# A change to a kernel

A Trainium2 kernel in Tile for eight cores. Each change is traced through the code before it is run; then its result is given, and at the end why.

## The reference

~~~python
import numpy as np
import jax
import jax.numpy as jnp
def _softmax(x, axis=-1):
    return jax.nn.softmax(x, axis=axis)
def _gelu(x):
    return jax.nn.gelu(x, approximate=True)
def _silu(x):
    return jax.nn.silu(x)
def _sigmoid(x):
    return jax.nn.sigmoid(x)
def _layernorm(x, axis=-1, eps=1e-05):
    m = jnp.mean(x, axis=axis, keepdims=True)
    v = jnp.var(x, axis=axis, keepdims=True)
    return (x - m) / jnp.sqrt(v + eps)
def _scatter_add(tgt, idx, src, axis=0):
    return tgt.at[idx].add(src)
def _segment_sum(src, seg, n):
    return jax.ops.segment_sum(src, seg, n)
kernel_name = 'mk_seq_postln_d1_jaxref_r8_7f47a7'
def setup_float32(seed: int=0):
    np.random.seed(seed)
    _w = jnp.asarray
    def _L0_attn_setup():
        import jax, jax.numpy as jnp
        import numpy as np
        import math
        D_MODEL, HEADS, KQ = (128, 16, 64)
        B, S = (4, 256)
        key = jax.random.key(0)
        k0, k1, k2, k3, k4 = jax.random.split(key, 5)
        scale = D_MODEL ** (-0.5)
        return {'x_BSE': jax.random.normal(k0, (B, S, D_MODEL), dtype=jnp.float32), 'w_q': jax.random.normal(k1, (D_MODEL, HEADS, KQ), dtype=jnp.float32) * scale, 'w_k': jax.random.normal(k2, (D_MODEL, HEADS, KQ), dtype=jnp.float32) * scale, 'w_v': jax.random.normal(k3, (D_MODEL, HEADS, KQ), dtype=jnp.float32) * scale, 'w_o': jax.random.normal(k4, (D_MODEL, HEADS, KQ), dtype=jnp.float32) * scale}
    _L0_attn_in = _L0_attn_setup()
    def _L0_ffn_setup():
        import jax, jax.numpy as jnp
        import numpy as np
        D_MODEL = 128
        EXPANSION = 4
        D_HIDDEN = D_MODEL * EXPANSION
        NUM_STAGES = int(np.log2(D_HIDDEN))
        def butterfly(y, weights, dim):
            lead = y.shape[:-1]
            for stage in range(weights.shape[0]):
                s = 2 ** stage
                nb = dim // (2 * s)
                yr = y.reshape(*lead, nb, 2, s)
                a = yr[..., 0, :]
                b = yr[..., 1, :]
                w = weights[stage].reshape(nb, s, 2, 2)
                na = w[..., 0, 0] * a + w[..., 0, 1] * b
                nb2 = w[..., 1, 0] * a + w[..., 1, 1] * b
                y = jnp.stack([na, nb2], axis=-2).reshape(*lead, dim)
            return y
        key = jax.random.key(0)
        ks = jax.random.split(key, 6)
        B, S = (4, 256)
        x = jax.random.normal(ks[0], (B, S, D_MODEL), jnp.float32)
        W_exp = jax.random.normal(ks[1], (D_MODEL, D_HIDDEN), jnp.float32) * 0.02
        b_exp = jnp.zeros((D_HIDDEN,), jnp.float32)
        up_weights = jax.random.normal(ks[2], (NUM_STAGES, D_HIDDEN // 2, 2, 2), jnp.float32) * 0.02
        up_bias = jnp.zeros((D_HIDDEN,), jnp.float32)
        down_weights = jax.random.normal(ks[3], (NUM_STAGES, D_HIDDEN // 2, 2, 2), jnp.float32) * 0.02
        W_con = jax.random.normal(ks[4], (D_HIDDEN, D_MODEL), jnp.float32) * 0.02
        b_con = jnp.zeros((D_MODEL,), jnp.float32)
        down_bias = jnp.zeros((D_MODEL,), jnp.float32)
        return dict(x=x, W_exp=W_exp, b_exp=b_exp, up_weights=up_weights, up_bias=up_bias, down_weights=down_weights, W_con=W_con, b_con=b_con, down_bias=down_bias)
    _L0_ffn_in = _L0_ffn_setup()
    _d = {'L0_attn_x_BSE': _L0_attn_in['x_BSE'], 'L0_attn_w_q': _L0_attn_in['w_q'], 'L0_attn_w_k': _L0_attn_in['w_k'], 'L0_attn_w_v': _L0_attn_in['w_v'], 'L0_attn_w_o': _L0_attn_in['w_o'], 'L0_ffn_W_exp': _L0_ffn_in['W_exp'], 'L0_ffn_b_exp': _L0_ffn_in['b_exp'], 'L0_ffn_up_weights': _L0_ffn_in['up_weights'], 'L0_ffn_up_bias': _L0_ffn_in['up_bias'], 'L0_ffn_down_weights': _L0_ffn_in['down_weights'], 'L0_ffn_W_con': _L0_ffn_in['W_con'], 'L0_ffn_b_con': _L0_ffn_in['b_con'], 'L0_ffn_down_bias': _L0_ffn_in['down_bias']}
    _x0 = _d['L0_attn_x_BSE']
    _d['L0_attn_x_BSE'] = jax.random.normal(jax.random.fold_in(jax.random.key(0), 1), (4, 1024, 128), dtype=_x0.dtype)
    del _x0
    return _d
def reference_float32(L0_attn_x_BSE, L0_attn_w_q, L0_attn_w_k, L0_attn_w_v, L0_attn_w_o, L0_ffn_W_exp, L0_ffn_b_exp, L0_ffn_up_weights, L0_ffn_up_bias, L0_ffn_down_weights, L0_ffn_W_con, L0_ffn_b_con, L0_ffn_down_bias):
    def _L0_attn_ref(x_BSE, w_q, w_k, w_v, w_o):
        import jax, jax.numpy as jnp
        import numpy as np
        import math
        D_MODEL, HEADS, KQ = (128, 16, 64)
        B, S = (4, 256)
        q_BSHK = jnp.einsum('BSE,EHK->BSHK', x_BSE, w_q)
        k_BMHK = jnp.einsum('BSE,EHK->BSHK', x_BSE, w_k)
        v_BMHK = jnp.einsum('BSE,EHK->BSHK', x_BSE, w_v)
        Kq = q_BSHK.shape[-1]
        logits_BSHM = jnp.einsum('BSHK,BMHK->BSHM', q_BSHK, k_BMHK) / math.sqrt(Kq)
        Sdim = logits_BSHM.shape[1]
        qpos = jnp.arange(Sdim)[:, None]
        mpos = jnp.arange(Sdim)[None, :]
        mask = jnp.where(qpos >= mpos, 0.0, -jnp.inf)[None, :, None, :]
        probs_BSHM = jax.nn.softmax(logits_BSHM + mask, axis=3)
        out_BSHK = jnp.einsum('BSHM,BMHK->BSHK', probs_BSHM, v_BMHK)
        return jnp.einsum('BSHK,EHK->BSE', out_BSHK, w_o)
    def _L0_ffn_ref(x, W_exp, b_exp, up_weights, up_bias, down_weights, W_con, b_con, down_bias):
        import jax, jax.numpy as jnp
        import numpy as np
        D_MODEL = 128
        EXPANSION = 4
        D_HIDDEN = D_MODEL * EXPANSION
        NUM_STAGES = int(np.log2(D_HIDDEN))
        def butterfly(y, weights, dim):
            lead = y.shape[:-1]
            for stage in range(weights.shape[0]):
                s = 2 ** stage
                nb = dim // (2 * s)
                yr = y.reshape(*lead, nb, 2, s)
                a = yr[..., 0, :]
                b = yr[..., 1, :]
                w = weights[stage].reshape(nb, s, 2, 2)
                na = w[..., 0, 0] * a + w[..., 0, 1] * b
                nb2 = w[..., 1, 0] * a + w[..., 1, 1] * b
                y = jnp.stack([na, nb2], axis=-2).reshape(*lead, dim)
            return y
        h = jnp.einsum('bsd,dh->bsh', x, W_exp) + b_exp
        h = butterfly(h, up_weights, D_HIDDEN)
        h = jax.nn.gelu(h + up_bias, approximate=False)
        h = butterfly(h, down_weights, D_HIDDEN)
        y = jnp.einsum('bsh,hd->bsd', h, W_con) + b_con
        return y + down_bias
    x = L0_attn_x_BSE
    x = _layernorm(x + _L0_attn_ref(x, L0_attn_w_q, L0_attn_w_k, L0_attn_w_v, L0_attn_w_o), axis=-1)
    x = _layernorm(x + _L0_ffn_ref(x, L0_ffn_W_exp, L0_ffn_b_exp, L0_ffn_up_weights, L0_ffn_up_bias, L0_ffn_down_weights, L0_ffn_W_con, L0_ffn_b_con, L0_ffn_down_bias), axis=-1)
    return x
_drawn_inputs = setup_float32
def setup_float32(seed=0):
    import zlib
    import numpy as np
    out = dict(_drawn_inputs(seed))
    spreads = {'L0_ffn_b_exp': (0.0, 0.1),
     'L0_ffn_up_bias': (0.0, 0.1),
     'L0_ffn_b_con': (0.0, 0.1),
     'L0_ffn_down_bias': (0.0, 0.1)}
    factors = {}
    for name, (base, spread) in spreads.items():
        noise = np.random.default_rng([zlib.crc32(name.encode()), seed]).standard_normal(out[name].shape)
        drawn = base * np.exp(spread * noise) if base else spread * noise
        out[name] = jnp.asarray(drawn.astype(out[name].dtype))
    for name, factor in factors.items():
        out[name] = (out[name] * factor).astype(out[name].dtype)
    return out
def setup_inputs():
    return {k: jnp.asarray(v).astype(jnp.bfloat16) for k, v in setup_float32(0).items()}
def reference(**inputs):
    out = reference_float32(**{k: v.astype(jnp.float32) for k, v in inputs.items()})
    return jax.tree.map(lambda v: v.astype(jnp.bfloat16), out)
~~~

## The kernel

This version passes the check below.

~~~python
from contextlib import ExitStack
import concourse.bass as bass
from concourse import mybir
from concourse.masks import make_identity
BF = mybir.dt.bfloat16
F32 = mybir.dt.float32
I32 = mybir.dt.int32
ALU = mybir.AluOpType
ACT = mybir.ActivationFunctionType
AX = mybir.AxisListType
PSUM = bass.MemoryType.PSUM
EPS = 1e-5
RG = [list(range(8))]
def input_shard_spec():
    return {
        "L0_attn_x_BSE": (("core_a", "core_b"), None, None),
        "L0_attn_w_q": (None, "hbm", None),
        "L0_attn_w_k": (None, "hbm", None),
        "L0_attn_w_v": (None, "hbm", None),
        "L0_attn_w_o": (None, "hbm", None),
    }
def kernel(tc, ins, outs):
    nc = tc.nc
    out = outs[0]
    x = ins["L0_attn_x_BSE"]
    with ExitStack() as es:
        cst = es.enter_context(tc.tile_pool(name="cst", bufs=1))
        wrk = es.enter_context(tc.tile_pool(name="wrk", bufs=3))
        ptp = es.enter_context(tc.tile_pool(name="ptp", bufs=6))
        sps = es.enter_context(tc.tile_pool(name="sps", bufs=2, space=PSUM))
        ops = es.enter_context(tc.tile_pool(name="ops", bufs=2, space=PSUM))
        mps = es.enter_context(tc.tile_pool(name="mps", bufs=2, space=PSUM))
        def misc(name="misc", dt=F32):
            return mps.tile([128, 512] if dt == F32 else [128, 1024], dt, name=name, tag="misc")
        ident = cst.tile([128, 128], BF, name="ident")
        make_identity(nc, ident[:])
        xk = cst.tile([128, 8, 128], BF, name="xk")
        wq = cst.tile([128, 512], BF, name="wq")
        wk = cst.tile([128, 512], BF, name="wk")
        wv = cst.tile([128, 512], BF, name="wv")
        wo = cst.tile([128, 512], BF, name="wo")
        def load_heads(eng, dst, key):
            eng.dma_start(out=dst[:], in_=ins[key][:, :, :].rearrange("e h k -> e (h k)"))
        nc.sync.dma_start(out=xk[:, 0:2, :], in_=x[0, 0:256, :].rearrange("(j p) d -> p j d", p=128))
        load_heads(nc.scalar, wk, "L0_attn_w_k")
        load_heads(nc.sync, wq, "L0_attn_w_q")
        load_heads(nc.scalar, wv, "L0_attn_w_v")
        nc.sync.dma_start(out=xk[:, 2:8, :], in_=x[0, 256:1024, :].rearrange("(j p) d -> p j d", p=128))
        load_heads(nc.sync, wo, "L0_attn_w_o")
        pid = nc.partition_id()
        par = pid % 2
        chunk = pid // 2
        other = chunk * 2 + (1 - par)
        nc.scalar.preload_act_table(ACT.Exp)
        wz = cst.tile([128, 128], BF, name="wz")
        nc.vector.memset(wz[:], 0.0)
        va = cst.tile([128, 8, 8, 65], BF, name="va")
        nc.gpsimd.memset(va[:, :, :, 64:65], 1.0)
        bw = [ins["L0_ffn_up_weights"], ins["L0_ffn_down_weights"]]
        wst = [cst.tile([128, 2, 2 ** s * 4], BF, name=f"wst{s}") for s in range(7)]
        for s in range(7):
            r = 2 ** s
            n = 64 // r
            for side in range(2):
                src = bw[side][s, bass.ds(chunk * 64, 64), :, :].rearrange("(n w) a b -> n (w a b)", w=r)
                nc.sync.dma_start(out=wst[s][:, side, :], in_=src.unsqueeze(1).to_broadcast([n, 2 * r, 4 * r]))
        w7 = cst.tile([128, 2, 2, 4], BF, name="w7")
        w8 = cst.tile([128, 2, 2, 4], BF, name="w8")
        for side in range(2):
            nc.sync.dma_start(out=w7[:, side, :, :], in_=bw[side][7, :, :, :].rearrange("(n p) a b -> p n (a b)", p=128))
            nc.sync.dma_start(out=w8[:, side, :, :], in_=bw[side][8, :, :, :].rearrange("(n p) a b -> p n (a b)", p=128))
        wexp = cst.tile([128, 128], BF, name="wexp")
        nc.sync.dma_start(out=wexp[:], in_=ins["L0_ffn_W_exp"][:, bass.ds(chunk * 128, 128)])
        wcon = cst.tile([128, 4, 128], BF, name="wcon")
        nc.sync.dma_start(out=wcon[:], in_=ins["L0_ffn_W_con"][:, :].rearrange("(c p) d -> p c d", p=128))
        bexp = cst.tile([128, 1], BF, name="bexp")
        upb = cst.tile([128, 4], BF, name="upb")
        brow = cst.tile([2, 128], BF, name="brow")
        with nc.allow_non_contiguous_dma(reason="small bias columns"):
            nc.sync.dma_start(out=bexp[:], in_=ins["L0_ffn_b_exp"][bass.ds(chunk * 128, 128)].rearrange("(p o) -> p o", o=1))
            nc.sync.dma_start(out=upb[:], in_=ins["L0_ffn_up_bias"][:].rearrange("(c p) -> p c", p=128))
        nc.sync.dma_start(out=brow[0:1, :], in_=ins["L0_ffn_b_con"][:].rearrange("(o d) -> o d", o=1))
        nc.sync.dma_start(out=brow[1:2, :], in_=ins["L0_ffn_down_bias"][:].rearrange("(o d) -> o d", o=1))
        hident = cst.tile([128, 128], BF, name="hident")
        nc.gpsimd.tensor_scalar(out=hident[:], in0=ident[:], scalar1=0.5, scalar2=None, op0=ALU.mult)
        nhalf = cst.tile([128, 4], F32, name="nhalf")
        nc.gpsimd.memset(nhalf[:], -0.5)
        ones2 = cst.tile([2, 128], BF, name="ones2")
        nc.gpsimd.memset(ones2[:], 1.0)
        xT = cst.tile([128, 1024], BF, name="xT")
        qT = cst.tile([128, 4, 1024], BF, name="qT")
        kT = cst.tile([128, 4, 1024], BF, name="kT")
        def evac(eng, dst, src):
            if eng == "a":
                nc.scalar.copy(dst, src)
            else:
                nc.vector.tensor_copy(dst, src)
        def proj_x(t, eng):
            ps = misc("xtp", BF)
            for b in range(2):
                nc.tensor.transpose(ps[:, b * 128:(b + 1) * 128], xk[:, 2 * t + b, :], ident[:])
            evac(eng, xT[:, 256 * t:256 * t + 256], ps[:, 0:256])
        def proj_qk(t, w, dst, hp0, n, eng):
            ps = misc("qkp")
            for i in range(n):
                hp = hp0 + i
                nc.tensor.matmul(ps[:, i * 256:(i + 1) * 256], lhsT=w[:, hp * 128:(hp + 1) * 128], rhs=xT[:, 256 * t:256 * t + 256], start=True, stop=True)
            evac(eng, dst[:, hp0:hp0 + n, 256 * t:256 * t + 256], ps[:, 0:n * 256].rearrange("p (n q) -> p n q", n=n))
        def proj_v(j, eng):
            ps = misc("vp")
            nc.tensor.matmul(ps[:], lhsT=xT[:, j * 128:(j + 1) * 128], rhs=wv[:], start=True, stop=True)
            evac(eng, va[:, j, :, 0:64], ps[:].rearrange("p (h k) -> p h k", h=8))
        woT = cst.tile([128, 4, 128], BF, name="woT")
        def proj_wo():
            ps = misc("wop", BF)
            for c in range(4):
                nc.tensor.transpose(ps[:, c * 128:(c + 1) * 128], wo[:, c * 128:(c + 1) * 128], ident[:])
            nc.vector.tensor_copy(woT[:].rearrange("p a b -> p (a b)"), ps[:, 0:512])
        def projections(t):
            e = "v"
            return [
                lambda: proj_x(t, e),
                lambda: proj_qk(t, wq, qT, 0, 2, e),
                lambda: proj_qk(t, wk, kT, 0, 2, e),
                lambda: proj_v(2 * t, e),
                lambda: proj_v(2 * t + 1, e),
                lambda: proj_qk(t, wq, qT, 2, 2, e),
                lambda: proj_qk(t, wk, kT, 2, 2, e),
            ]
        class Unit:
            pass
        units = []
        for t in range(4):
            for hp in range(4):
                order = list(range(t))
                order.insert(0 if t == 1 and hp == 3 else min(t, 1), None)
                for k, jp in enumerate(order):
                    u = Unit()
                    u.t, u.hp, u.jp = t, hp, jp
                    u.diag = jp is None
                    u.first = k == 0
                    u.last = k == t
                    units.append(u)
        def s_mm(u):
            t, hp = u.t, u.hp
            ps = sps.tile([128, 2, 512], F32, name="s", tag="s")
            p = ptp.tile([128, 2, 512], BF, name="pt", tag="pt")
            def mm(dst, hh, j, q0, n):
                r0 = hh * 64
                nc.tensor.matmul(dst, lhsT=kT[r0:r0 + 64, hp, j * 128:(j + 1) * 128], rhs=qT[r0:r0 + 64, hp, q0:q0 + n], start=True, stop=True, skip_group_check=True)
            if u.diag:
                for hh in range(2):
                    mm(ps[:, hh, 0:256], hh, 2 * t, 256 * t, 256)
                for hh in range(2):
                    mm(ps[:, hh, 256:384], hh, 2 * t + 1, 256 * t + 128, 128)
                nc.scalar.activation(p[:, :, 0:384], ps[:, :, 0:384], ACT.Exp, scale=0.125)
                pm = p[:].rearrange("p h (b q) -> p h b q", q=128)[:, :, 0::2, :]
                nc.gpsimd.affine_select(out=pm, in_=pm, pattern=[[0, 2], [0, 2], [1, 128]], compare_op=ALU.is_ge, fill=0.0, base=0, channel_multiplier=-1)
            else:
                for b in range(2):
                    for hh in range(2):
                        mm(ps[:, hh, b * 256:(b + 1) * 256], hh, 2 * u.jp + b, 256 * t, 256)
                nc.scalar.activation(p[:], ps[:], ACT.Exp, scale=0.125)
            u.p = p
        rall = [cst.tile([128, 4, 2, 2], F32, name=f"rall{t}") for t in range(4)]
        ot = [cst.tile([128, 4, 256], BF, name=f"ot{t}") for t in range(2)]
        obox = {}
        def av_mm(u):
            t, hp = u.t, u.hp
            if u.first:
                obox[(t, hp)] = ops.tile([128, 2, 2, 65], F32, name="o", tag="o")
            o = obox[(t, hp)]
            blocks = []
            for hh in range(2):
                if u.diag:
                    blocks += [(0, hh, 2 * t, 0), (1, hh, 2 * t, 128), (1, hh, 2 * t + 1, 256)]
                else:
                    blocks += [(qt, hh, 2 * u.jp + b, b * 256 + qt * 128) for b in range(2) for qt in range(2)]
            for i, (qt, hh, j, c0) in enumerate(blocks):
                nc.tensor.matmul(o[:, qt, hh, :], lhsT=u.p[:, hh, c0:c0 + 128], rhs=va[:, j, 2 * hp + hh, :], start=(u.first and i == 0), stop=u.last, skip_group_check=True)
            if u.last:
                r = rall[t][:, hp, :, :]
                nc.vector.reciprocal(r, o[:, :, :, 64])
                on = wrk.tile([128, 2, 2, 64], BF, name="on", tag="on")
                nc.vector.tensor_tensor(out=on[:], in0=o[:, :, :, 0:64], in1=r.unsqueeze(3).to_broadcast([128, 2, 2, 64]), op=ALU.mult)
                u.on = on
        def o_transpose(u):
            ps = misc("otp", BF)
            for qt in range(2):
                nc.tensor.transpose(ps[:, qt * 128:(qt + 1) * 128], u.on[:, qt, :, :].rearrange("p h k -> p (h k)"), ident[:])
            nc.vector.tensor_copy(ot[u.t % 2][:, u.hp, :], ps[:, 0:256])
        ysend = [cst.tile([128, 130], BF, name=f"ysend{t}") for t in range(4)]
        yrecv = [cst.tile([128, 8, 130], BF, name=f"yrecv{t}") for t in range(4)]
        yown = [cst.tile([128, 128], F32, name=f"yown{t}") for t in range(4)]
        pre = [cst.tile([128, 128], F32, name=f"pre{t}") for t in range(4)]
        x1T = cst.tile([128, 512], BF, name="x1T")
        of = [cst.tile([128, 128], BF, name=f"of{t}") for t in range(4)]
        for t in range(4):
            nc.gpsimd.memset(ysend[t][:, 128:130], 0.0)
        fm = cst.tile([128, 4], BF, name="fm")
        onec = cst.tile([128, 1], BF, name="onec")
        nc.gpsimd.memset(onec[:], 1.0)
        wsend = cst.tile([128, 260], BF, name="wsend")
        nc.gpsimd.memset(wsend[:], 0.0)
        wall = cst.tile([128, 8, 260], BF, name="wall")
        every = [cst.tile([128, 8, 128], BF, name=f"every{t}") for t in range(4)]
        def ln_stats(srcs):
            n = len(srcs)
            st = wrk.tile([128, n, 6], F32, name="st", tag=f"st{n}")
            mv = wrk.tile([128, n, 2], F32, name="mv", tag=f"mv{n}")
            rs = wrk.tile([128, n], F32, name="rs", tag=f"rs{n}")
            for i in range(n):
                nc.vector.bn_stats(out=st[:, i, :], in_=srcs[i])
            for i in range(n):
                nc.vector.bn_aggr(out=mv[:, i, :], in_=st[:, i, :])
            ve = wrk.tile([128, n], F32, name="ve", tag=f"ve{n}")
            nc.vector.tensor_scalar_add(ve[:], mv[:, :, 1], EPS)
            nc.gpsimd.tensor_tensor(rs[:], ve[:], nhalf[:, 0:n], op=ALU.pow)
            return srcs, mv, rs
        def ln_apply(a, dsts):
            srcs, mv, rs = a
            for i in range(len(srcs)):
                nc.vector.tensor_scalar(out=dsts[i], in0=srcs[i], scalar1=mv[:, i, 0:1], scalar2=rs[:, i:i + 1], op0=ALU.subtract, op1=ALU.mult)
        with tc.collective(replica_groups=RG, shared_outs=[wall[:]] + [b[:] for b in yrecv] + [e[:] for e in every], sems=9) as cc:
            def bcast(dst, src, k):
                inc = cc.remote_dma_broadcast_einops(dst[:], src[:], remote_sem=cc.sems[k], repeat="R p f -> S p R f")
                cc.wait_inc(cc.sems[k], inc, acquire=[dst[:]])
            def y_mm(y, t, hp):
                for qt in range(2):
                    yq = y[:, qt * 128:(qt + 1) * 128]
                    if hp is None:
                        lh = xT[:, 256 * t:256 * t + 256].rearrange("p (q two) -> p two q", two=2)[:, qt, :]
                        nc.tensor.matmul(yq, lhsT=lh, rhs=hident[:], start=(qt == 0), stop=False, skip_group_check=True)
                    else:
                        lh = ot[t % 2][:, hp, :].rearrange("p (q two) -> p two q", two=2)[:, qt, :]
                        nc.tensor.matmul(yq, lhsT=lh, rhs=woT[:, hp, :], start=False, stop=(hp == 3), skip_group_check=True)
            def finish_t(t):
                y = misc("y")
                y_mm(y, t, None)
                for hp in range(4):
                    y_mm(y, t, hp)
                flags_t(t)
                send_t(t, y)
                nc.vector.tensor_copy(yown[t][:], y[:, bass.ds(par * 128, 128)])
            def flags_t(t):
                rf = rall[t][:].rearrange("p a b c -> p (a b c)")
                g1 = wrk.tile([128, 16], F32, name="g1", tag="g1")
                g2 = wrk.tile([128, 16], F32, name="g2", tag="g2")
                nc.vector.tensor_scalar(out=g1[:], in0=rf, scalar1=1e-30, scalar2=None, op0=ALU.is_ge)
                nc.vector.scalar_tensor_tensor(out=g2[:], in0=rf, scalar=1e30, in1=g1[:], op0=ALU.is_le, op1=ALU.mult)
                nc.vector.tensor_reduce(out=ysend[t][:, 128:129], in_=g2[:], axis=AX.X, op=ALU.min)
            def send_t(t, y):
                nc.vector.tensor_copy(ysend[t][:, 0:128], y[:, bass.ds((1 - par) * 128, 128)])
                bcast(yrecv[t], ysend[t], t)
            def recv_t(t):
                nc.vector.tensor_tensor(out=pre[t][:], in0=yown[t][:], in1=yrecv[t][:, bass.ds(other, 1), 0:128].rearrange("p o d -> p (o d)"), op=ALU.add)
                nc.vector.tensor_reduce(out=fm[:, t:t + 1], in_=yrecv[t][:, :, 128], axis=AX.X, op=ALU.min)
            n1 = {}
            def norm1_stats(t):
                n1[t] = ln_stats([pre[t][:]])
            def norm1_apply(t):
                x1b = wrk.tile([128, 128], BF, name="x1b", tag="x1b")
                ln_apply(n1[t], [x1b[:]])
                n1[t] = x1b
            def norm1_tr(t):
                ps = misc("x1p", BF)
                nc.tensor.transpose(ps[:, 0:128], n1[t][:], ident[:])
                nc.vector.tensor_copy(x1T[:, t * 128:(t + 1) * 128], ps[:, 0:128])
            kk = cst.tile([128, 2, 2, 2, 2, 2], F32, name="kk")
            prep = {}
            def ffn_prep_pool():
                eng = nc.gpsimd
                m1 = cst.tile([128, 7], F32, name="m1")
                m0 = cst.tile([128, 7], F32, name="m0")
                idx = cst.tile([128, 1], I32, name="idx")
                nc.gpsimd.iota(idx[:], pattern=[[0, 1]], base=0, channel_multiplier=1)
                ib = cst.tile([128, 7], I32, name="ib")
                for s in range(7):
                    nc.vector.tensor_scalar(out=ib[:, s:s + 1], in0=idx[:], scalar1=s, scalar2=1, op0=ALU.logical_shift_right, op1=ALU.bitwise_and)
                nc.vector.tensor_copy(m1[:], ib[:])
                nc.vector.tensor_scalar(out=m0[:], in0=m1[:], scalar1=-1.0, scalar2=1.0, op0=ALU.mult, op1=ALU.add)
                yield
                tcur = None
                for s in range(7):
                    r = 2 ** s
                    w4 = wst[s][:].rearrange("p a (w o i) -> p a o w i", o=2, i=2)
                    sel = cst.tile([128, 2, 2, r], F32, name=f"sel{s}")
                    sel1 = cst.tile([128, 2, 2, r], F32, name=f"selb{s}")
                    eng.tensor_scalar(out=sel[:], in0=w4[:, :, :, :, 0], scalar1=m0[:, s:s + 1], scalar2=None, op0=ALU.mult)
                    if s > 4:
                        yield
                    eng.tensor_scalar(out=sel1[:], in0=w4[:, :, :, :, 1], scalar1=m1[:, s:s + 1], scalar2=None, op0=ALU.mult)
                    if s > 2:
                        yield
                    eng.tensor_tensor(sel[:], sel[:], sel1[:], op=ALU.add)
                    if s > 5:
                        yield
                    if tcur is None:
                        tcur = sel[:].rearrange("p a o w -> p a (o w)")
                    else:
                        tn = cst.tile([128, 2, 2, r], BF if s == 6 else F32, name=f"tn{s}")
                        for o in range(2):
                            eng.tensor_tensor(tn[:, :, o, :], tcur, sel[:, :, o, :], op=ALU.mult)
                        tcur = tn[:].rearrange("p a o w -> p a (o w)")
                    yield
                prep["M"] = tcur
            wet = cst.tile([128, 129], BF, name="wet")
            kc = cst.tile([128, 4], F32, name="kc")
            xa = cst.tile([128, 128], F32, name="xa")
            xb = cst.tile([128, 128], BF, name="xb")
            mT = cst.tile([128, 128], BF, name="mT")
            def ffn_kk():
                for side in range(2):
                    for o8 in range(2):
                        a7 = w7[:, side, :, :].rearrange("p i8 (o7 i7) -> p o7 i8 i7", o7=2)
                        a8 = w8[:, side, :, o8 * 2:o8 * 2 + 2].unsqueeze(3).to_broadcast([128, 2, 2, 2])
                        nc.vector.tensor_tensor(out=kk[:, side, o8, :, :, :], in0=a7, in1=a8, op=ALU.mult)
                kv = kk[:].rearrange("p a b c d e -> p a (b c) (d e)")
                nc.vector.tensor_copy(kc[:].unsqueeze(2), kv[:, 1, :, bass.ds(chunk, 1)])
            def ffn_wet():
                ps = misc("wet", BF)
                nc.tensor.transpose(ps[:, 0:128], wexp[:], ident[:])
                nc.vector.tensor_copy(wet[:, 0:128], ps[:, 0:128])
                nc.vector.tensor_copy(wet[:, 128:129], bexp[:])
            def ffn_x(co):
                if co == 0:
                    nc.vector.tensor_scalar(out=xa[:], in0=wcon[:, 0, :], scalar1=kc[:, 0:1], scalar2=None, op0=ALU.mult)
                else:
                    dst = xb if co == 3 else xa
                    nc.vector.scalar_tensor_tensor(out=dst[:], in0=wcon[:, co, :], scalar=kc[:, co:co + 1], in1=xa[:], op0=ALU.mult, op1=ALU.add)
            def ffn_mT():
                ps = misc("mTp", BF)
                nc.tensor.transpose(ps[:, 0:128], prep["M"][:, 1, :], ident[:])
                nc.vector.tensor_copy(mT[:], ps[:, 0:128])
            def ffn_prep_send():
                ps = misc("yp")
                nc.tensor.matmul(ps[:, 0:129], lhsT=prep["M"][:, 0, :], rhs=wet[:], start=True, stop=True, skip_group_check=True)
                nc.tensor.matmul(ps[:, 130:258], lhsT=mT[:], rhs=xb[:], start=True, stop=True, skip_group_check=True)
                nc.vector.tensor_copy(wsend[:, 0:129], ps[:, 0:129])
                nc.vector.tensor_copy(wsend[:, 130:258], ps[:, 130:258])
                bcast(wall, wsend, 4)
            wup = cst.tile([128, 512], BF, name="wup")
            bup = cst.tile([128, 4], F32, name="bup")
            dg = cst.tile([128, 16, 128], BF, name="dg")
            def ffn_prep_dg(co):
                kv = kk[:].rearrange("p a b c d e -> p a (b c) (d e)")
                for ci in range(4):
                    nc.vector.tensor_scalar(out=dg[:, co * 4 + ci, :], in0=ident[:], scalar1=kv[:, 0, co, ci:ci + 1], scalar2=None, op0=ALU.mult)
            def ffn_prep_all():
                kv = kk[:].rearrange("p a b c d e -> p a (b c) (d e)")
                wpair = wall[:].rearrange("p (c two) f -> p c two f", two=2)[:, :, 0, :]
                ps = misc("wupp")
                for co in range(4):
                    for ci in range(4):
                        nc.tensor.matmul(ps[:, co * 128:(co + 1) * 128], lhsT=wall[:, 2 * ci, 0:128], rhs=dg[:, co * 4 + ci, :], start=(ci == 0), stop=(ci == 3))
                nc.vector.tensor_copy(wup[:], ps[:])
                tb = cst.tile([128, 4, 4], F32, name="tb")
                nc.vector.tensor_tensor(out=tb[:], in0=kv[:, 0, :, :], in1=wpair[:, :, 128].unsqueeze(1).to_broadcast([128, 4, 4]), op=ALU.mult)
                tb2 = cst.tile([128, 4], F32, name="tb2")
                nc.vector.reduce_sum(out=tb2[:], in_=tb[:], axis=AX.X)
                nc.vector.tensor_tensor(out=bup[:], in0=tb2[:], in1=upb[:], op=ALU.add)
            def up(b0, b1, ps_list, x1):
                for b in range(b0, b1):
                    nc.tensor.matmul(ps_list[b - b0], lhsT=wup[:, b * 128:(b + 1) * 128], rhs=x1, start=True, stop=True, skip_group_check=True)
            def gelu(g, ps_list):
                for b in range(4):
                    nc.scalar.activation(g[:, b, :], ps_list[b], ACT.Gelu, bias=bup[:, b:b + 1])
            def down(z, g, i, t):
                nc.tensor.matmul(z, lhsT=ones2[:], rhs=brow[:], start=True, stop=False, skip_group_check=True)
                nc.tensor.matmul(z, lhsT=x1T[:, t * 128:(t + 1) * 128], rhs=ident[:], start=False, stop=False, skip_group_check=True)
                for b in range(4):
                    nc.tensor.matmul(z, lhsT=g[:, b, i * 128:(i + 1) * 128], rhs=wall[:, 2 * b, 130:258], start=False, stop=(b == 3), skip_group_check=True)
            def ship(ts):
                for t in ts:
                    bcast(every[t], of[t], 5 + t)
                for t in ts:
                    ov = out[:, :, :].rearrange("b (t p two) d -> t p b (two d)", t=4, two=2)
                    nc.sync.dma_start(out=ov[t], in_=every[t][:].rearrange("p (b two) d -> p b (two d)", two=2))
            events = {}
            def later(step, *fs):
                events.setdefault(step, []).extend(fs)
            def warm(n):
                for _ in range(n):
                    nc.tensor.matmul(wps[:, 0, 0:128], lhsT=wz[:], rhs=wz[:], start=True, stop=True, skip_group_check=True)
            LAG = 3
            ENG = {mybir.EngineType.PE, mybir.EngineType.Activation, mybir.EngineType.DVE, mybir.EngineType.Pool}
            with tc.manual_schedule(engines=ENG):
                wps = sps.tile([128, 2, 512], F32, name="s", tag="s")
                warm(16)
                proj_x(0, "v")
                warm(4)
                proj_qk(0, wk, kT, 0, 1, "v")
                proj_qk(0, wq, qT, 0, 1, "a")
                warm(4)
                A, V = "a", "v"
                later(0, lambda: proj_qk(0, wq, qT, 1, 1, A), lambda: proj_qk(0, wk, kT, 1, 1, V), lambda: proj_v(0, V))
                later(1, lambda: proj_qk(0, wq, qT, 2, 2, A), lambda: proj_qk(0, wk, kT, 2, 2, V), lambda: proj_v(1, V))
                later(2, lambda: proj_x(1, V))
                later(3, lambda: proj_qk(1, wq, qT, 0, 2, A), lambda: proj_qk(1, wk, kT, 0, 2, V))
                later(4, lambda: proj_v(2, V))
                later(5, lambda: proj_v(3, A), lambda: proj_qk(1, wq, qT, 2, 2, V))
                later(6, lambda: proj_qk(1, wk, kT, 2, 2, A))
                later(7, proj_wo)
                later(8, lambda: proj_x(2, V))
                later(9, lambda: proj_qk(2, wq, qT, 0, 2, A))
                later(10, lambda: proj_qk(2, wk, kT, 0, 2, V))
                later(11, lambda: proj_v(4, A))
                later(12, lambda: proj_v(5, V))
                later(14, lambda: proj_qk(2, wq, qT, 2, 2, V))
                later(15, lambda: proj_qk(2, wk, kT, 2, 2, V))
                later(17, lambda: proj_x(3, V))
                later(18, lambda: proj_qk(3, wq, qT, 0, 2, V))
                later(19, lambda: proj_qk(3, wk, kT, 0, 2, V))
                later(20, lambda: proj_v(6, V))
                later(21, lambda: proj_v(7, V))
                later(23, lambda: proj_qk(3, wq, qT, 2, 2, V))
                later(25, lambda: proj_qk(3, wk, kT, 2, 2, V))
                gen = ffn_prep_pool()
                for k in range(24):
                    later(1 + k, lambda: next(gen, None))
                later(16, ffn_kk)
                later(18, ffn_wet)
                for co in range(4):
                    later(19 + co, lambda co=co: ffn_x(co))
                later(25, ffn_mT)
                later(27, ffn_prep_send)
                for co in range(4):
                    later(28 + co, lambda co=co: ffn_prep_dg(co))
                later(34, ffn_prep_all)
                stage_last = {0: 3, 1: 11, 2: 23, 3: 39}
                for t in range(3):
                    f = stage_last[t] + LAG + 2
                    later(f, lambda t=t: finish_t(t))
                    later(f + 5, lambda t=t: recv_t(t), lambda t=t: norm1_stats(t))
                    later(f + 7, lambda t=t: norm1_apply(t))
                    later(f + 8, lambda t=t: norm1_tr(t))
                for i in range(len(units)):
                    s_mm(units[i])
                    if i >= LAG:
                        av_mm(units[i - LAG])
                    for f in events.pop(i, []):
                        f()
                    if i >= LAG + 1 and units[i - LAG - 1].last:
                        o_transpose(units[i - LAG - 1])
                assert not events, sorted(events)
                g012 = cst.tile([128, 4, 384], BF, name="g012")
                g3 = cst.tile([128, 4, 128], BF, name="g3")
                n = len(units)
                av_mm(units[n - 3])
                s1 = sps.tile([128, 2, 512], F32, name="s", tag="s")
                nc.scalar.preload_act_table(ACT.Gelu)
                up(0, 2, [s1[:, 0, 0:384], s1[:, 1, 0:384]], x1T[:, 0:384])
                av_mm(units[n - 2])
                y = misc("y")
                y_mm(y, 3, None)
                for hp in range(3):
                    y_mm(y, 3, hp)
                av_mm(units[n - 1])
                s2 = sps.tile([128, 2, 512], F32, name="s", tag="s")
                up(2, 4, [s2[:, 0, 0:384], s2[:, 1, 0:384]], x1T[:, 0:384])
                gelu(g012, [s1[:, 0, 0:384], s1[:, 1, 0:384], s2[:, 0, 0:384], s2[:, 1, 0:384]])
                o_transpose(units[n - 1])
                flags_t(3)
                y_mm(y, 3, 3)
                send_t(3, y)
                nc.scalar.copy(yown[3][:], y[:, bass.ds(par * 128, 128)])
                recv_t(3)
                norm1_stats(3)
            with tc.manual_schedule(engines=ENG):
                s3 = sps.tile([128, 2, 512], F32, name="s", tag="s")
                z = misc("z")
                norm1_apply(3)
                down(z[:, 0:128], g012, 0, 0)
                norm1_tr(3)
                down(z[:, 128:256], g012, 1, 1)
                p3 = [s3[:, b // 2, (b % 2) * 128:(b % 2) * 128 + 128] for b in range(4)]
                up(0, 4, p3, x1T[:, 384:512])
                gelu(g3, p3)
                down(z[:, 256:384], g012, 2, 2)
                a2 = ln_stats([z[:, t * 128:(t + 1) * 128] for t in range(3)])
                z3 = misc("z")
                down(z3[:, 0:128], g3, 0, 3)
                ln_apply(a2, [of[t][:] for t in range(3)])
                a3 = ln_stats([z3[:, 0:128]])
                ship([0, 1, 2])
                ln_apply(a3, [of[3][:]])
                ship([3])
~~~

## The check

Each version is built for the chip and then run in the instruction-level simulator with its race detector on. The run must end, and the outputs must be finite and agree with the reference within bounds. A version can fail by a data race, a semaphore race, a deadlock, NaN or inf, wrong values, a read of memory that it has not written, or a refusal by the build. The simulator fills memory that was never written with NaN and refuses most reads of bytes that still belong to an earlier tile. Tile gives a tile its slot at its first write; tiles of one tag take their slots in the order in which the code first writes them, while other ready work may be reordered; a deadlock over slots is found when the kernel is built. The race detector takes semaphore waits and drains, with what follows from them, as order. Queue order serves between TensorE's matmuls and transposes, except in the row-tile case below; on another engine it does not order a compute instruction's write after an earlier compute instruction's read, whatever the distance. It also counts as data races, when nothing orders them, two engines on one PSUM bank and 32-partition quadrant, reads included; two matmuls from different row tiles of one tiling mode into one bank and quadrant; and two Pool instructions in which different Q7 cores both read or both write the same 16 partitions, the cores being counted from each operand's start partition. A wait on an engine's compute instruction covers its earlier compute instructions. Most reads of SBUF or PSUM bytes last written under another tensor's name are refused, padding included.

## Change 1, to the kernel above

~~~diff
--- before.py
+++ after.py
@@ -31,7 +31,10 @@
         ops = es.enter_context(tc.tile_pool(name="ops", bufs=2, space=PSUM))
         mps = es.enter_context(tc.tile_pool(name="mps", bufs=2, space=PSUM))
         def misc(name="misc", dt=F32):
-            return mps.tile([128, 512] if dt == F32 else [128, 1024], dt, name=name, tag="misc")
+            nmisc[0] += 1
+            early = nmisc[0] <= 14 and nmisc[0] % 2 == 0
+            return (ops if early else mps).tile([128, 512] if dt == F32 else [128, 1024], dt, name=name, tag="o" if early else "misc")
+        nmisc = [0]
         ident = cst.tile([128, 128], BF, name="ident")
         make_identity(nc, ident[:])
         xk = cst.tile([128, 8, 128], BF, name="xk")
@@ -168,8 +171,8 @@
         def av_mm(u):
             t, hp = u.t, u.hp
             if u.first:
-                obox[(t, hp)] = ops.tile([128, 2, 2, 65], F32, name="o", tag="o")
-            o = obox[(t, hp)]
+                obox[(t, hp)] = ops.tile([128, 512], F32, name="o", tag="o")
+            o = obox[(t, hp)][:, 0:260].rearrange("p (a b c) -> p a b c", a=2, b=2)
             blocks = []
             for hh in range(2):
                 if u.diag:
@@ -386,15 +389,16 @@
             ENG = {mybir.EngineType.PE, mybir.EngineType.Activation, mybir.EngineType.DVE, mybir.EngineType.Pool}
             with tc.manual_schedule(engines=ENG):
                 wps = sps.tile([128, 2, 512], F32, name="s", tag="s")
-                warm(16)
-                proj_x(0, "v")
+                A, V = "a", "v"
+                warm(14)
+                proj_x(0, V)
                 warm(4)
-                proj_qk(0, wk, kT, 0, 1, "v")
-                proj_qk(0, wq, qT, 0, 1, "a")
-                warm(4)
-                A, V = "a", "v"
-                later(0, lambda: proj_qk(0, wq, qT, 1, 1, A), lambda: proj_qk(0, wk, kT, 1, 1, V), lambda: proj_v(0, V))
-                later(1, lambda: proj_qk(0, wq, qT, 2, 2, A), lambda: proj_qk(0, wk, kT, 2, 2, V), lambda: proj_v(1, V))
+                proj_qk(0, wk, kT, 0, 1, V)
+                proj_qk(0, wq, qT, 0, 1, A)
+                proj_qk(0, wq, qT, 1, 1, A)
+                proj_qk(0, wk, kT, 1, 1, V)
+                later(0, lambda: proj_qk(0, wq, qT, 2, 2, A), lambda: proj_qk(0, wk, kT, 2, 2, V))
+                later(1, lambda: proj_v(0, V), lambda: proj_v(1, V))
                 later(2, lambda: proj_x(1, V))
                 later(3, lambda: proj_qk(1, wq, qT, 0, 2, A), lambda: proj_qk(1, wk, kT, 0, 2, V))
                 later(4, lambda: proj_v(2, V))
@@ -429,10 +433,10 @@
                 later(34, ffn_prep_all)
                 stage_last = {0: 3, 1: 11, 2: 23, 3: 39}
                 for t in range(3):
-                    f = stage_last[t] + LAG + 2
+                    f = stage_last[t] + LAG + 3
                     later(f, lambda t=t: finish_t(t))
-                    later(f + 5, lambda t=t: recv_t(t), lambda t=t: norm1_stats(t))
-                    later(f + 7, lambda t=t: norm1_apply(t))
+                    later(f + 4, lambda t=t: recv_t(t), lambda t=t: norm1_stats(t))
+                    later(f + 6, lambda t=t: norm1_apply(t))
                     later(f + 8, lambda t=t: norm1_tr(t))
                 for i in range(len(units)):
                     s_mm(units[i])
@@ -440,8 +444,8 @@
                         av_mm(units[i - LAG])
                     for f in events.pop(i, []):
                         f()
-                    if i >= LAG + 1 and units[i - LAG - 1].last:
-                        o_transpose(units[i - LAG - 1])
+                    if i >= LAG + 2 and units[i - LAG - 2].last:
+                        o_transpose(units[i - LAG - 2])
                 assert not events, sorted(events)
                 g012 = cst.tile([128, 4, 384], BF, name="g012")
                 g3 = cst.tile([128, 4, 128], BF, name="g3")
~~~

### Trace

1. The diff, hunk by hunk.
 - `misc`: a counter `nmisc` sends calls 2, 4, …, 14 to pool `ops`, tag "o". All other calls stay in `mps`, tag "misc".
 - `av_mm`: the accumulator tile becomes `[128, 512]` F32, viewed as `[:, 0:260]` split 2×2×65.
 - Start of the schedule: `warm(14)` replaces `warm(16)`, the last `warm(4)` goes, the hp 1 projections move before the loop, the hp 2–3 projections move to step 0, and `proj_v(0)` and `proj_v(1)` move to step 1.
 - Stage events: `f = stage_last[t] + LAG + 3`, with receive at f+4, apply at f+6 and transpose at f+8.
 - Loop: `o_transpose` lags by `LAG + 2` instead of `LAG + 1`. This touches tags "on" and "misc" and the buffers `ot[0]` and `ot[1]`.

2. `nmisc`. Is the name bound before use? `nmisc = [0]` follows the definition of `misc`, and the first call is in `proj_x(0, V)`, much later. The closure finds it.

3. Calls to `misc` in emission order:
 - Before the loop: 1 `proj_x(0)`, 2 wk hp0 (ops), 3 wq hp0, 4 wq hp1 (ops), 5 wk hp1.
 - Step 0: 6 wq hp2–3 (ops), 7 wk hp2–3. Step 1: 8 `proj_v(0)` (ops), 9 `proj_v(1)`.
 - Step 2: 10 `proj_x(1)` (ops). Step 3: 11 wq t=1, 12 wk t=1 (ops).
 - Step 4: 13 `proj_v(2)`. Step 5: 14 `proj_v(3)` (ops), then 15.

 Tag "o" is therefore first written in the order 2, 4, 6, 8, 10, o(0,0), 12, o(0,1), o(0,2), 14, o(0,3), and then only accumulators.

4. Can the two "o" slots deadlock? Every projection tile is evacuated in the call that writes it. For t=0 every unit is first and last, so `av_mm` reads its tile with `reciprocal` and `tensor_tensor` before the next tile appears. Accumulators that live over several units begin with o(1,0) at step 7, after call 14. Each slot wait points to an earlier instruction in every engine's written order, so no cycle arises.

5. PSUM size and written bits. A `[128,512]` F32 tile is 2048 B, and `[128,1024]` BF is also 2048 B, so each is one bank. `sps` 2×2, `ops` 2 and `mps` 2 make 8 banks, as before.
 Could an accumulator add onto leftover projection data? The first block has `start=(u.first and i == 0)` and writes 128 partitions. The Trainium skill's PSUM page states that such a matmul clears the bits of the whole bank on the quadrants it writes. The other three column groups then overwrite on first touch and add afterwards. The reads `o[:, :, :, 64]` and `o[:, :, :, 0:64]` lie inside columns 0–259, all written by the blocks. This closes.

6. The moved projections.
 - Unit 0 needs hp 0 and unit 1 needs hp 1; both are made before the loop.
 - Unit 2 needs hp 2; made in step 0, read in step 2. Unit 3 is the same.
 - `av_mm(units[0])` at step 3 reads `va[:, 0]` and `va[:, 1]`, made in step 1.
 - Unit 4 (t=1) at step 4 reads step 3's qT, whose xT comes from step 2.

 All producers come first, under the same tile names.

7. The removed `warm(4)`. `wps` is never read. Its last writer is now the `warm(4)` before the wk projection, and the slot is reused by unit 1's "s" tile. PE order runs the same way, so nothing is lost.

8. `finish_t` against the later `o_transpose`. Unit 3 is transposed at step 3+5 = 8, after that step's events, and `finish_t(0)` is at 3+3+3 = 9. Unit 11 goes at 16, finish at 17. Unit 23 goes at 28, finish at 29. Each finish follows its last transpose by one step. The last event is 29+8 = 37, below 40, so `assert not events` holds.

9. Tag "on", three slots. At t=0 the tiles are written at steps 3, 4, 5, 6, and their transposes are emitted at the ends of steps 5, 6, 7, 8. The fourth tile, at step 6, needs the slot freed by unit 0's transpose at step 5, which is earlier. No deadlock.

10. Receives. `recv_t` moves from 4+… relative positions only: for t=0 it is at step 13 (previously 8+5 = 13), for t=1 at 21, for t=2 at 33. It follows `bcast`, which contains `cc.wait_inc(... acquire=[dst[:]])`, and each t still has its own `cc.sems[t]`. The order of sends (wall at 27, t=2 at 29) is the same on every core. No new wait is created.

11. The tail of the loop. Does the longer lag still transpose every last unit? Unit counts are 4, 8, 12 and 16, so there are 40 units, and t=3 occupies 24–39. Its last units are 27 (hp 0), 31 (hp 1), 35 (hp 2) and 39 (hp 3).
 The condition `if i >= LAG + 2 and units[i - LAG - 2].last` handles unit i−5. Unit 27 goes at i=32 and unit 31 at i=36. Unit 35 would need i=40, but the loop ends at i=39, which handles unit 34, not a last one. With the old lag of 4, unit 35 fell exactly on i=39.

12. Does the code after the loop make up for it? It runs `av_mm(units[n - 3])`, `av_mm(units[n - 2])`, `av_mm(units[n - 1])`, and a single `o_transpose(units[n - 1])`, which is unit 39. No hunk adds a transpose of unit 35. So `ot[3 % 2][:, 2, :]`, that is `ot[1][:, 2, :]`, is not written for t=3.

13. What does the read find? `for hp in range(3): y_mm(y, 3, hp)` includes hp 2 and reads `ot[1][:, 2, :]`. The last writer is t=1's hp 2 transpose: with units 4–11 two per hp, hp 2's last is unit 9, transposed at step 14. It is the same tensor, written and finite, so neither a NaN nor an unwritten-memory refusal arises. The read of initialised bytes is ordered after that old write by the tracked dependency, so it is no race either.

14. Size of the error. On every core, rows 768–1023 receive the attention of rows 256–511 for two of its eight heads. With both cores of a pair, 4 of 16 heads are wrong. Logits have a spread near 1, so averaging alone leaves head outputs of at least around 0.055 for t=3 and 0.08 for t=1. With `w_o` at 128^-0.5 and 256 contracted elements, the error before the norm is at least about 1.4 × 0.1 = 0.14, beside a residual of about 1. It affects a quarter of the tokens, far above bf16 rounding. The flags in `flags_t` test only `rall`, which is right for unit 35, so nothing hides or turns it into NaN. The exact bounds are not printed.

15. Weighing. The pool split, the accumulator view, the moved projections and the event times close in steps 3–10. The missing transpose of unit 35 is certain on every schedule. It leaves stale finite data in `ot[1][:, 2, :]`, which is consumed for t=3. The forecast is that the build and run complete, and that the last quarter of the rows disagrees with the reference.

Verdict before the run: it gives wrong values (chance of passing: 4 in 100).

### Result

The version gave wrong values.

~~~text
AssertionError: relative error 1.035689e-01 > 2e-2
assert 0.10356892513299204 < 0.02
~~~

## Trying a fix

Steps 11 to 13 found this fault. The message's relative error, 1.035689e-01 against the bound 2e-2, fits the stale `ot[1][:, 2, :]` of step 13. The repair must supply the transpose of `units[n - 5]` before `y_mm(y, 3, 2)`, keeping the longer lag.

~~~diff
--- before.py
+++ after.py
@@ -451,4 +451,5 @@
                 g3 = cst.tile([128, 4, 128], BF, name="g3")
                 n = len(units)
+                o_transpose(units[n - 5])
                 av_mm(units[n - 3])
                 s1 = sps.tile([128, 2, 512], F32, name="s", tag="s")
~~~

With n = 40 the added call transposes unit 35, whose `on` tile was written by `av_mm` at step 38, and fills `ot[1][:, 2, :]` before the t=3 read. Its only slot demand is one more "misc" tile, evacuated within the call, and it comes before `y` takes a slot. It reads `on` before unit 39 writes the next one. The remaining risk is a second error hidden by the first; steps 3 to 10 leave little room for it. Chance of passing: 94 in 100.

The patched version passed the check.

The pass confirms that unit 35's missing transpose was the only fault that the check reports. It ran in the simulator, not on a chip. The patch cures the fault, but gives up the added lag for unit 35: its transpose again follows the work of i=39, as in the unchanged kernel. Just before `y = misc("y")` would also precede the `hp` 2 matmul. No run tested the change's other hunks alone.

## Why change 1 failed

When a loop's lag grows, the items past its last trip have to be issued after it. The rule comes from the code: the test reaches unit i−5 and i stops at 39. Before the change, `LAG + 1` matched unit 35 exactly on that last trip, so the single transpose after the loop was enough. The failing program lacks the instruction, so a chip would compute the same wrong rows (not run).

The trace in hindsight. Steps 11 to 13 decided it, and they hold. One clause of step 1 is false: `proj_v(1)` does not move, since it already stood at step 1; only `proj_v(0)` moves there. Nothing in the forecast rests on it. Step 14 left the bounds open; its rough 0.14 before the norm on a quarter of the rows is of the size of the reported error, though the formula of the relative error is not printed. The patched version's pass agrees, in the simulator, with steps 3 to 10 closing the pool split, accumulator view, moved projections and event times.

To carry over. When a software-pipelined loop's lag grows, list the work items that the last trip no longer reaches and check that the code after the loop issues each of them before its consumer. A reused buffer can otherwise supply old finite data without any memory error.
